# A change to a kernel

A Trainium2 kernel in Tile for eight cores. Each change is traced through the code before it is run; then its result is given, and at the end why.

## The inputs

From the reference program:

~~~python
kernel_name = 'mk_flamingo_gated_d1_seqx_r4_14b053'
~~~

The reference program's inputs, by name, type and shape, before any split over the cores:

~~~text
x: bfloat16 [32, 100, 256]
ctx_1024: bfloat16 [32, 361, 256]
g_xattn: bfloat16 [1]
g_ffn: bfloat16 [1]
L0_xattn_Wq: bfloat16 [256, 256]
L0_xattn_bq: bfloat16 [256]
L0_xattn_Wk: bfloat16 [256, 256]
L0_xattn_bk: bfloat16 [256]
L0_xattn_Wv: bfloat16 [256, 256]
L0_xattn_bv: bfloat16 [256]
L0_xattn_Wo: bfloat16 [256, 256]
L0_xattn_bo: bfloat16 [256]
L0_ffn_gate_weight: bfloat16 [8, 256]
L0_ffn_gate_bias: bfloat16 [8]
L0_ffn_up_weights: bfloat16 [8, 128, 256]
L0_ffn_down_weights: bfloat16 [8, 256, 128]
L0_ffn_shared_up_weight: bfloat16 [512, 256]
L0_ffn_shared_down_weight: bfloat16 [256, 512]
~~~

## The kernel

This version passes the check below.

~~~python
import numpy as np
import ml_dtypes
import concourse.tile as tile
from concourse import bass, mybir
BF = mybir.dt.bfloat16
F32 = mybir.dt.float32
ACT = mybir.ActivationFunctionType
ALU = mybir.AluOpType
AX = mybir.AxisListType
EIGHT = ("core_a", "core_b", "hbm")
GROUPS = [list(range(8))]
NB, SQ, SK, D, H = 4, 100, 361, 256, 16
KT = ((0, 121), (121, 120), (241, 120))
TT = ((0, 96), (96, 96), (192, 96), (288, 112))
def input_shard_spec():
    return {
        "x": (EIGHT, None, None),
        "ctx_1024": (EIGHT, None, None),
        "L0_ffn_up_weights": (EIGHT, None, None),
        "L0_ffn_down_weights": (EIGHT, None, None),
        "L0_ffn_shared_up_weight": (("core_a", "core_b"), "hbm"),
        "L0_ffn_shared_down_weight": ("hbm", ("core_a", "core_b")),
    }
def kernel(tc, ins, outs):
    nc = tc.nc
    out = outs[0].rearrange("b s d -> (b s) d").rearrange("(r t) d -> r t d", r=8)
    x = ins["x"].rearrange("b s d -> (b s) d")
    ctx = ins["ctx_1024"].rearrange("b s d -> (b s) d")
    ident_np = np.eye(128, dtype=np.float32).astype(ml_dtypes.bfloat16)
    p32 = np.arange(128) % 32
    mask_np = np.stack([(p32 < 16) * 0.25, (p32 >= 16) * 0.25], 1).astype(np.float32)
    rmask_np = (np.arange(128)[:, None] // 32 == np.arange(4)[None, :]).astype(np.float32)
    rmask_d = nc.inline_tensor(rmask_np, name="rmask_c")
    ident_d = nc.inline_tensor(ident_np, name="ident_c")
    mask_d = nc.inline_tensor(mask_np, name="mask_c")
    with (
        tc.sbuf_pool(name="const", bufs=1) as cp,
        tc.sbuf_pool(name="work", bufs=2) as wp,
        tc.sbuf_pool(name="pp", bufs=3) as ppool,
        tc.psum_pool(name="scp", bufs=4) as scp,
        tc.psum_pool(name="avp", bufs=1) as avp,
        tc.psum_pool(name="gpp", bufs=3) as gpp,
    ):
        def gp(shape, dt=F32):
            return gpp.tile(shape, dt, name="gp", tag="gp")
        def sp(shape, dt=F32):
            return scp.tile(shape, dt, name="sc", tag="sc")
        xall = cp.tile([128, 4, D], BF, name="xall")
        xq = cp.tile([100, 4, D], BF, name="xq")
        cg = [cp.tile([128, 3, D], BF, name=f"ctx{g}") for g in range(4)]
        wk, wq, wv, wo = (cp.tile([128, 2, D], BF, name=n) for n in ("wk", "wq", "wv", "wo"))
        ident = cp.tile([128, 128], BF, name="ident")
        mask = cp.tile([128, 2], F32, name="mask")
        rmask = cp.tile([128, 4], F32, name="rmask")
        bqk = cp.tile([128, 4], BF, name="bqk")
        gts = cp.tile([128, 2], BF, name="gts")
        gbias = cp.tile([128, 8], BF, name="gbias")
        wup = cp.tile([128, D], BF, name="wup")
        wdn = cp.tile([128, 2, 128], BF, name="wdn")
        wsu = cp.tile([128, 128], BF, name="wsu")
        wsd = cp.tile([128, 128], BF, name="wsd")
        gw = cp.tile([8, D], BF, name="gw")
        bvp = cp.tile([128, 2], BF, name="bvp")
        bor = cp.tile([1, D], BF, name="bor")
        def ctx_load(eng, g):
            if g < 3:
                eng.dma_start(out=cg[g][:], in_=ctx[g * 384:(g + 1) * 384, :].rearrange("(t p) d -> p t d", p=128))
            else:
                eng.dma_start(out=cg[3][:, 0:2, :], in_=ctx[1152:1408, :].rearrange("(t p) d -> p t d", p=128))
                eng.dma_start(out=cg[3][0:36, 2, :], in_=ctx[1408:1444, :])
        def w_load(eng, t, name):
            eng.dma_start(out=t[:], in_=ins[name].rearrange("(k p) d -> p k d", p=128))
        nc.sync.dma_start(out=xq[:, 0, :], in_=x[0:100, :])
        ctx_load(nc.scalar, 0)
        nc.scalar.preload_act_table_set("natural_log_exp_and_others")
        nc.sync.dma_start(out=ident[:], in_=ident_d[:, :])
        w_load(nc.sync, wk, "L0_xattn_Wk")
        w_load(nc.sync, wq, "L0_xattn_Wq")
        nc.gpsimd.dma_start(out=mask[:], in_=mask_d[:, :])
        nc.sync.dma_start(out=bqk[:, 2:4], in_=ins["L0_xattn_bk"].rearrange("(k p) -> p k", p=128))
        nc.sync.dma_start(out=bqk[:, 0:2], in_=ins["L0_xattn_bq"].rearrange("(k p) -> p k", p=128))
        w_load(nc.sync, wv, "L0_xattn_Wv")
        ctx_load(nc.sync, 1)
        nc.sync.dma_start(out=xq[:, 1:4, :], in_=x[100:400, :].rearrange("(t p) d -> p t d", p=100))
        nc.sync.dma_start(out=wup[:], in_=ins["L0_ffn_up_weights"].rearrange("e i h -> (e i) h"))
        nc.sync.dma_start(out=wdn[:], in_=ins["L0_ffn_down_weights"].rearrange("e (k p) i -> p (e k) i", p=128))
        nc.sync.dma_start(out=wsu[:], in_=ins["L0_ffn_shared_up_weight"][:, :])
        nc.sync.dma_start(out=wsd[:], in_=ins["L0_ffn_shared_down_weight"][:, :])
        ctx_load(nc.sync, 2)
        ctx_load(nc.sync, 3)
        for u in range(2):
            for c in range(2):
                r0 = c * 128 + u * 64
                nc.sync.dma_start(out=wo[c * 64:c * 64 + 64, u, :], in_=ins["L0_xattn_Wo"][r0:r0 + 64, :])
                nc.gpsimd.dma_start(out=bvp[c * 64:c * 64 + 64, u:u + 1], in_=ins["L0_xattn_bv"][r0:r0 + 64][:, None])
        nc.sync.dma_start(out=xall[:96, 0:3, :], in_=x[0:288, :].rearrange("(t p) d -> p t d", p=96))
        nc.sync.dma_start(out=xall[:112, 3, :], in_=x[288:400, :])
        nc.gpsimd.dma_start(out=bor[:], in_=ins["L0_xattn_bo"][None, :])
        nc.gpsimd.dma_start(out=gts[:, 0:1], in_=ins["g_xattn"][None, :].to_broadcast([128, 1]))
        nc.gpsimd.dma_start(out=gts[:, 1:2], in_=ins["g_ffn"][None, :].to_broadcast([128, 1]))
        nc.gpsimd.dma_start(out=gbias[:], in_=ins["L0_ffn_gate_bias"][None, :].to_broadcast([128, 8]))
        nc.gpsimd.dma_start(out=gw[:], in_=ins["L0_ffn_gate_weight"][:, :])
        nc.gpsimd.dma_start(out=rmask[:], in_=rmask_d[:, :])
        ones = cp.tile([128, 2, 32], BF, name="ones")
        nc.vector.memset(ones[:], 0.0)
        nc.vector.memset(ones[:, 0, 0:16], 1.0)
        nc.vector.memset(ones[:, 1, 16:32], 1.0)
        onerow = cp.tile([1, 128], BF, name="onerow")
        nc.vector.memset(onerow[:], 1.0)
        vz = cp.tile([128, 12, 8, 64], BF, name="vz")
        vzu = vz[:].rearrange("p a h e -> p (a h e)").bitcast(mybir.dt.uint32)
        for j in range(4):
            nc.gpsimd.memset(vzu[:, j * 768:(j + 1) * 768], 0)
        onecol = cp.tile([128, 1], BF, name="onecol")
        nc.gpsimd.memset(onecol[:], 1.0)
        epst = cp.tile([128, 1], F32, name="epst")
        nc.vector.memset(epst[:], 1e-5)
        sent = cp.tile([128, 4, 32], F32, name="sent")
        nc.gpsimd.memset(sent[:], 3.0e38)
        sfp = cp.tile([128, 4, 2, 8], F32, name="sfp")
        nc.gpsimd.memset(sfp[:], -3.0e38)
        def ln_stats(src, n, st, mv, rs):
            nc.vector.bn_stats(out=st[:n], in_=src)
            nc.vector.bn_aggr(out=mv[:n], in_=st[:n])
            nc.scalar.activation(rs[:n], mv[:n, 1:2], ACT.Ln, bias=epst[:n])
            nc.scalar.activation(rs[:n], rs[:n], ACT.Exp, scale=-0.5)
        def ln_apply(src, n, dst, st, mv, rs):
            nc.vector.tensor_scalar(out=dst, in0=src, scalar1=mv[:n, 0:1], scalar2=rs[:n], op0=ALU.subtract, op1=ALU.mult)
        def layernorm(src, n, dst):
            t = [wp.tile([128, w], F32, name=f"ln{w}", bufs=4) for w in (6, 2, 1)]
            ln_stats(src, n, *t)
            ln_apply(src, n, dst, *t)
        tg = cp.tile([128, 2], F32, name="tg")
        xnT = cp.tile([128, 2, 400], BF, name="xnT")
        xns = [cp.tile([128, D], BF, name=f"xn{i}") for i in range(4)]
        qb = cp.tile([128, 2, 2, 400], BF, name="qb")
        def ln1_t(i):
            ps = gp([128, 2, 128], BF)
            for k in range(2):
                nc.tensor.transpose(ps[:, k, 0:100], xns[i][:100, k * 128:(k + 1) * 128], ident[:100, :100])
            nc.vector.tensor_copy(xnT[:, :, i * 100:i * 100 + 100], ps[:, :, 0:100])
        def qproj(lo, hi):
            for c in range(2):
                ps = gp([128, hi - lo])
                for k in range(2):
                    nc.tensor.matmul(ps[:], wq[:, k, c * 128:(c + 1) * 128], xnT[:, k, lo:hi], start=k == 0, stop=k == 1)
                nc.vector.scalar_tensor_tensor(
                    out=qb[:, c, :, lo:hi], in0=ps[:].unsqueeze(1).to_broadcast([128, 2, hi - lo]), scalar=bqk[:, c:c + 1],
                    in1=mask[:].unsqueeze(2).to_broadcast([128, 2, hi - lo]), op0=ALU.add, op1=ALU.mult)
        ctxT = cp.tile([128, 2, 1444], BF, name="ctxT")
        def ctx_group0():
            for k in range(2):
                ps = gp([128, 384], BF)
                for t in range(3):
                    nc.tensor.transpose(ps[:, t * 128:(t + 1) * 128], cg[0][:, t, k * 128:(k + 1) * 128], ident[:])
                if k == 0:
                    nc.vector.tensor_copy(ctxT[:, k, 0:384], ps[:])
                else:
                    nc.scalar.copy(ctxT[:, k, 0:384], ps[:])
        def ctx_group(g):
            w = 384 if g < 3 else 292
            ps = gp([128, 2, 384], BF)
            for t in range(3):
                n = min(128, w - t * 128)
                for k in range(2):
                    nc.tensor.transpose(ps[:, k, t * 128:t * 128 + n], cg[g][:n, t, k * 128:(k + 1) * 128], ident[:n, :n])
            nc.vector.tensor_copy(ctxT[:, :, g * 384:g * 384 + w], ps[:, :, 0:w])
        kT = cp.tile([128, 2, 1444], BF, name="kT")
        def kproj(b, c):
            if True:
                ps = gp([128, SK])
                for k in range(2):
                    nc.tensor.matmul(ps[:], wk[:, k, c * 128:(c + 1) * 128], ctxT[:, k, b * SK:(b + 1) * SK], start=k == 0, stop=k == 1)
                if c == 0 or b == 0:
                    nc.scalar.activation(kT[:, c, b * SK:(b + 1) * SK], ps[:], ACT.Identity, bias=bqk[:, 2 + c:3 + c])
                else:
                    nc.vector.tensor_scalar(out=kT[:, c, b * SK:(b + 1) * SK], in0=ps[:], scalar1=bqk[:, 2 + c:3 + c], scalar2=None, op0=ALU.add)
        def vproj(b, js):
            if True:
                ps = gp([128, len(js), D])
                for jj, j in enumerate(js):
                    k0, kn = KT[j]
                    for k in range(2):
                        nc.tensor.matmul(ps[:kn, jj, :], ctxT[:, k, b * SK + k0:b * SK + k0 + kn], wv[:, k, :], start=k == 0, stop=k == 1)
                kn = KT[js[0]][1]
                src = ps[:kn].rearrange("p j (h a d) -> p (j h) a d", h=8, a=2)
                dst = vz[:kn, b * 3 + js[0]:b * 3 + js[0] + len(js)].rearrange("p j h e -> p (j h) e")
                base = dst[:, :, 0:16]
                dst4 = bass.AP(tensor=base.tensor, offset=base.offset, ap=[base.ap[0], base.ap[1], [48, 2], base.ap[2]])
                nc.vector.tensor_copy(dst4, src)
        attnT = cp.tile([128, 2, 400], BF, name="attnT")
        live = {}
        def scores(m):
            b, j = m // 3, m % 3
            k0, kn = KT[j]
            scs = [sp([128, 512]) for _ in range(4)]
            p = ppool.tile([128, 4, 400], BF, name="p")
            for c in range(2):
                for i in range(4):
                    r = 32 * i
                    nc.tensor.matmul(
                        scs[i][:kn, c * 200:(c + 1) * 200],
                        kT[r:r + 32, c, b * SK + k0:b * SK + k0 + kn],
                        qb[r:r + 32, c, :, b * SQ:(b + 1) * SQ],
                        start=True, stop=True)
            for i in range(4):
                nc.scalar.activation(p[:kn, i], scs[i][:kn, 0:400], ACT.Exp)
            live[m] = p
        def avstep(m):
            b, j = m // 3, m % 3
            kn = KT[j][1]
            p = live.pop(m)
            if j == 0:
                live["av"] = avp.tile([128, 512], F32, name="av")
            av = live["av"]
            for u in range(2):
                for z in range(2):
                    for ab in range(2):
                        for c in range(2):
                            for i in range(2):
                                q = 32 * (2 * c + i)
                                o = av[q:q + 32, z * 256 + u * 100:z * 256 + u * 100 + 100]
                                w = vz[:kn, b * 3 + j, c * 4 + 2 * u + i, ab * 32:ab * 32 + 32] if z == 0 else ones[:kn, ab, :]
                                nc.tensor.matmul(o, w, p[:kn, 2 * u + i, c * 200 + ab * 100:c * 200 + ab * 100 + 100],
                                                 start=(j == 0 and u == 0 and z == 0 and ab == 0),
                                                 stop=(j == 2 and ab == 1), skip_group_check=True)
            if j == 2:
                lz = wp.tile([128, 200], F32, name="lz")
                rz = wp.tile([128, 200], F32, name="rz")
                nc.scalar.activation(lz[:], av[:, 256:456], ACT.Ln)
                nc.scalar.activation(rz[:], lz[:], ACT.Exp, scale=-1.0)
                nc.vector.tensor_tensor(out=attnT[:, :, b * SQ:(b + 1) * SQ], in0=av[:, 0:200].rearrange("p (u q) -> p u q", u=2),
                                        in1=rz[:].rearrange("p (u q) -> p u q", u=2), op=ALU.mult)
                okm = wp.tile([128, 200], BF, name="okm")
                lz2 = wp.tile([128, 200], F32, name="lz2")
                nc.gpsimd.tensor_tensor(out=lz2[:], in0=lz[:], in1=lz[:], op=ALU.mult)
                nc.gpsimd.tensor_scalar(out=okm[:], in0=lz2[:], scalar1=1600.0, scalar2=None, op0=ALU.is_le)
                live["okm"] = okm
        def flag(b):
            ps = gp([1, 200])
            nc.tensor.matmul(ps[:], onecol[:], live.pop("okm")[:], start=True, stop=True)
            cnt = wp.tile([1, 201], F32, name="cnt")
            nc.scalar.activation(cnt[:, 0:200], ps[:], ACT.Identity, accum_out=cnt[:, 200:201])
            fi = wp.tile([1, 1], mybir.dt.int32, name="fi")
            nc.scalar.copy(fi[:], cnt[:, 200:201])
            live["fi"] = fi
        def load_flag():
            return nc.values_load(live.pop("fi")[:],
                                  skip_runtime_bounds_check_because="a count of at most 128 * 200 that is only compared")
        qm = cp.tile([128, 4, 4, SQ], BF, name="qm")
        vc = cp.tile([128, 3, 4, 4, 16], BF, name="vc")
        oall = cp.tile([SQ, 16, 16], BF, name="oall")
        oper = cp.tile([SQ, 2, 128], BF, name="oper")
        def exact_attention(b):
            qs = slice(b * SQ, (b + 1) * SQ)
            for r4 in range(4):
                nc.vector.tensor_scalar(out=qm[:, :, r4, :], in0=qb[:, :, :, qs].rearrange("p c a q -> p (c a) q"),
                                        scalar1=rmask[:, r4:r4 + 1], scalar2=None, op0=ALU.mult)
            for j, (k0, kn) in enumerate(KT):
                for ab in range(2):
                    nc.vector.tensor_copy(vc[:kn, j, ab:4:2, :, :],
                                          vz[:kn, b * 3 + j, :, ab * 48:ab * 48 + 16].rearrange("p (c r) d -> p c r d", c=2))
            for c in range(2):
                with tc.For_i(c * 8, c * 8 + 8) as h:
                    ps = gp([SQ, SK])
                    nc.tensor.matmul(ps[:], qm[:].rearrange("p a r q -> p (a r) q")[:, bass.ds(h, 1), :],
                                     kT[:, c, b * SK:(b + 1) * SK], start=True, stop=True)
                    nm = wp.tile([SQ, 2], F32, name="nm", bufs=1)
                    nc.vector.tensor_reduce(out=nm[:, 0:1], in_=ps[:], axis=AX.X, op=ALU.max, negate=True)
                    pex = wp.tile([SQ, SK], BF, name="pex", bufs=1)
                    nc.scalar.activation(pex[:], ps[:], ACT.Exp, bias=nm[:, 0:1], accum_out=nm[:, 1:2])
                    pt = gp([128, 3, SQ], BF)
                    pts = wp.tile([128, 3, SQ], BF, name="pts", bufs=1)
                    for j, (k0, kn) in enumerate(KT):
                        nc.tensor.transpose(pt[:kn, j, :], pex[:, k0:k0 + kn], ident[:SQ, :SQ])
                        nc.vector.tensor_copy(pts[:kn, j, :], pt[:kn, j, :])
                    po = gp([SQ, 16])
                    for j, (k0, kn) in enumerate(KT):
                        nc.tensor.matmul(po[:], pts[:kn, j, :], vc[:kn, j].rearrange("p a r d -> p (a r) d")[:, bass.ds(h, 1), :],
                                         start=j == 0, stop=j == 2)
                    nc.vector.reciprocal(nm[:, 1:2], nm[:, 1:2])
                    nc.vector.tensor_scalar(out=oall[:, bass.ds(h, 1), :], in0=po[:].unsqueeze(1), scalar1=nm[:, 1:2], scalar2=None, op0=ALU.mult)
            for u in range(2):
                for c in range(2):
                    nc.vector.tensor_copy(
                        oper[:, u, c * 64:c * 64 + 64].rearrange("q (i a d) -> q a i d", i=2, a=2),
                        oall[:, c * 8:c * 8 + 8, :].rearrange("q (a v i) d -> q a v i d", a=2, v=2)[:, :, u])
            pt = gp([128, 2, SQ], BF)
            for u in range(2):
                nc.tensor.transpose(pt[:, u, :], oper[:, u, :], ident[:SQ, :SQ])
            nc.vector.tensor_copy(attnT[:, :, qs], pt[:])
        fmine = cp.tile([128, 768], BF, name="fmine")
        fall = cp.tile([128, 8, 768], BF, name="fall")
        gT = cp.tile([128, 2, 8], BF, name="gT")
        bias = cp.tile([128, D], F32, name="bias")
        xb = cp.tile([128, 4, D], F32, name="xb")
        def ffn_weights():
            ps = gp([128, 768], BF)
            for k in range(2):
                nc.tensor.transpose(ps[:, k * 128:(k + 1) * 128], wup[:, k * 128:(k + 1) * 128], ident[:])
                nc.tensor.transpose(ps[:, 384 + k * 128:384 + (k + 1) * 128], wdn[:, k, :], ident[:])
            nc.tensor.transpose(ps[:, 256:384], wsu[:], ident[:])
            nc.tensor.transpose(ps[:, 640:768], wsd[:], ident[:])
            nc.vector.tensor_copy(fmine[:], ps[:])
            with tc.collective(replica_groups=GROUPS, shared_outs=[fall[:]], sems=1) as cc:
                inc = cc.remote_dma_broadcast_einops(fall[:], fmine[:], remote_sem=cc.sems[0], repeat="R p f -> S p R f")
                cc.wait_inc(cc.sems[0], 16, acquire=[fall[:]])
        def ffn_consts():
            ps = gp([128, 2, 8], BF)
            for k in range(2):
                nc.tensor.transpose(ps[:, k, :], gw[:, k * 128:(k + 1) * 128], ident[:8, :8])
            nc.vector.tensor_copy(gT[:], ps[:])
            bvb = cp.tile([128, 2, 128], BF, name="bvb")
            nc.vector.tensor_copy(bvb[:], bvp[:].unsqueeze(2).to_broadcast([128, 2, 128]))
            ps = gp([128, D])
            for u in range(2):
                nc.tensor.matmul(ps[:], bvb[:, u, :], wo[:, u, :], start=u == 0, stop=False)
            nc.tensor.matmul(ps[:], onerow[:], bor[:], start=False, stop=True)
            nc.vector.tensor_scalar(out=bias[:], in0=ps[:], scalar1=tg[:, 0:1], scalar2=None, op0=ALU.mult)
            for i, (t0, n) in enumerate(TT):
                nc.gpsimd.tensor_tensor(out=xb[:n, i, :], in0=xall[:n, i, :], in1=bias[:n], op=ALU.add)
        mine = cp.tile([128, 4, D], BF, name="mine")
        bank = gp
        def ffn(i, redo=False):
            t0, n = TT[i]
            gp = sp if i == 3 and not redo else bank
            if i < 3:
                with tc.If(load_flag() < 25600, preferred_fallthrough_block=False):
                    exact_attention(i)
            x1 = wp.tile([128, D], F32, name="x1", bufs=4)
            ps = gp([128, D])
            for u in range(2):
                nc.tensor.matmul(ps[:n], attnT[:, u, t0:t0 + n], wo[:, u, :], start=u == 0, stop=u == 1)
            nc.vector.scalar_tensor_tensor(out=x1[:n], in0=ps[:n], scalar=tg[:n, 0:1], in1=xb[:n, i, :], op0=ALU.mult, op1=ALU.add)
            xn = wp.tile([128, D], BF, name="xn2")
            layernorm(x1[:n], n, xn[:n])
            yield
            ps = gp([128, 2, 128], BF)
            for k in range(2):
                nc.tensor.transpose(ps[:, k, 0:n], xn[:n, k * 128:(k + 1) * 128], ident[:n, :n])
            xT = wp.tile([128, 2, 128], BF, name="xT")
            nc.vector.tensor_copy(xT[:, :, 0:n], ps[:, :, 0:n])
            yield
            lg = gp([128, 8])
            for k in range(2):
                nc.tensor.matmul(lg[:n], xT[:, k, 0:n], gT[:, k, :], start=k == 0, stop=k == 1)
            sc = wp.tile([128, 8], F32, name="rsc")
            nc.scalar.activation(sc[:n], lg[:n], ACT.Exp, scale=-1.0)
            nc.vector.tensor_scalar(out=sc[:n], in0=sc[:n], scalar1=1.0, scalar2=None, op0=ALU.add)
            nc.vector.reciprocal(sc[:n], sc[:n])
            sf = sfp[:, i]
            nc.vector.tensor_tensor(out=sf[:n, :, 0:4], in0=sc[:n].rearrange("p (g e) -> p g e", g=2), in1=gbias[:n].rearrange("p (g e) -> p g e", g=2), op=ALU.add)
            t8 = wp.tile([128, 2, 8], F32, name="t8")
            for g in range(2):
                nc.vector.max(out=t8[:n, g, :], in_=sf[:n, g, :])
            gs = wp.tile([128, 2], F32, name="gs")
            nc.vector.tensor_tensor(out=gs[:n], in0=t8[:n, :, 0], in1=t8[:n, :, 1], op=ALU.add)
            mk = wp.tile([128, 8], F32, name="mk")
            for g in range(2):
                nc.vector.scalar_tensor_tensor(out=mk[:n, g * 4:g * 4 + 4], in0=gs[:n, 0:1].to_broadcast([n, 4]), scalar=gs[:n, 1:2],
                                               in1=sf[:n, g, 0:4], op0=ALU.is_ge if g == 0 else ALU.is_lt, op1=ALU.mult)
            m8 = sent[:, i]
            nc.vector.max(out=m8[:n, 0:8], in_=mk[:n])
            rp = wp.tile([128, 8], F32, name="rp")
            nc.vector.match_replace(out=rp[:n], in_to_replace=m8[:n].rearrange("p (a b) -> p a b", b=8)[:, :, 0:2], in_values=mk[:n], imm_value=-3.0e38)
            w8 = wp.tile([128, 8], F32, name="w8")
            ws = wp.tile([128, 1], F32, name="ws")
            nc.vector.scalar_tensor_tensor(out=w8[:n], in0=rp[:n], scalar=-3.0e38, in1=sc[:n], op0=ALU.is_equal, op1=ALU.mult, accum_out=ws[:n])
            nc.vector.tensor_scalar(out=ws[:n], in0=ws[:n], scalar1=1e-20, scalar2=0.4, op0=ALU.add, op1=ALU.mult)
            nc.vector.reciprocal(ws[:n], ws[:n])
            cw = wp.tile([128, 8], BF, name="cw")
            nc.vector.tensor_scalar(out=cw[:n], in0=w8[:n], scalar1=ws[:n], scalar2=None, op0=ALU.mult)
            rs = []
            for g in range(3):
                ps = gp([128, 4, 128])
                for e in range(4):
                    for k in range(2):
                        lw = fall[:, g * 4 + e, k * 128:(k + 1) * 128] if g < 2 else fall[:, 2 * e + k, 256:384]
                        nc.tensor.matmul(ps[:, e, 0:n], lw, xT[:, k, 0:n], start=k == 0, stop=k == 1)
                r = wp.tile([128, 4, 128], BF, name="r", bufs=6)
                nc.scalar.activation(r[:, :, 0:n], ps[:, :, 0:n], ACT.Relu)
                rr = wp.tile([128, 4, 128], BF, name="rr", bufs=6)
                if i == 3:
                    nc.scalar.activation(rr[:, :, 0:n], r[:, :, 0:n], ACT.Square)
                else:
                    nc.gpsimd.tensor_tensor(out=rr[:, :, 0:n], in0=r[:, :, 0:n], in1=r[:, :, 0:n], op=ALU.mult)
                rs.append(rr)
                yield
            r2 = []
            for g in range(2):
                pc = gp([128, 4, 128])
                for e in range(4):
                    nc.tensor.matmul(pc[:, e, 0:n], cw[:n, g * 4 + e:g * 4 + e + 1].to_broadcast([n, 128]), ident[:n, :n], start=True, stop=True)
                t = wp.tile([128, 4, 128], BF, name="r2", bufs=4)
                nc.vector.tensor_tensor(out=t[:, :, 0:n], in0=rs[g][:, :, 0:n], in1=pc[:, :, 0:n], op=ALU.mult)
                r2.append(t)
            r2.append(rs[2])
            yield
            ps = gp([128, D])
            for gi, g in enumerate((2, 0, 1)):
                if gi == 1 or (gi == 2 and i == 2):
                    yield
                if gi == 1:
                    if i == 3 and not redo:
                        ok = load_flag()
                for e in range(4):
                    rw_ = fall[:, g * 4 + e, 384:640] if g < 2 else fall[:, 2 * e:2 * e + 2, 640:768]
                    nc.tensor.matmul(ps[:n], r2[g][:, e, 0:n], rw_, start=(gi == 0 and e == 0), stop=(gi == 2 and e == 3))
            nc.vector.scalar_tensor_tensor(out=mine[:n, i, :], in0=ps[:n], scalar=tg[:n, 1:2], in1=x1[:n], op0=ALU.mult, op1=ALU.add)
            if i == 3 and not redo:
                with tc.If(ok < 25600, preferred_fallthrough_block=False):
                    exact_attention(i)
                    for _ in ffn(i, True):
                        pass
            yield
        gens = [ffn(i) for i in range(4)]
        F = lambda i: lambda: next(gens[i])
        C = lambda g: lambda: ctx_group(g)
        K = lambda b: lambda: (kproj(b, 0), kproj(b, 1))
        V = lambda b: lambda: (vproj(b, (0,)), vproj(b, (1, 2)))
        T = lambda i: lambda: ln1_t(i)
        W = lambda w: lambda: dmf(w)
        X = lambda b: lambda: flag(b)
        plan = [
            [K(1), ffn_weights, T(1)],
            [V(1), lambda: qproj(100, 200), T(2), T(3)],
            [C(2), lambda: qproj(200, 400), ffn_consts],
            [X(0), K(2), W(768)],
            [F(0), V(2), W(512)],
            [F(0), C(3), W(256), F(0), F(0), F(0)],
            [X(1), K(3), W(512), F(0)],
            [F(1), V(3), F(0), F(0)],
            [F(1), W(512), F(1), F(1), F(1)],
            [X(2), W(1024), F(1)],
            [F(2)],
            [F(1), W(512), F(3), F(2), F(2)],
            [F(1), F(2), F(3), F(2), X(3), F(3), F(3), F(2), F(3), F(2), F(2), F(3), F(2), F(3), F(3)],
        ]
        with tc.manual_schedule(engines={mybir.EngineType.PE, mybir.EngineType.Activation, mybir.EngineType.DVE}):
            warm = cp.tile([128, 512], BF, name="warm")
            nc.vector.memset(warm[:], 0.0)
            wps = avp.tile([128, 512], F32, name="av")
            def dm(k, w=512):
                for _ in range(k):
                    nc.tensor.matmul(wps[:, 0:w], warm[:, 0:128], warm[:, 0:w], start=True, stop=True)
            dm(6)
            layernorm(xq[:, 0, :], 100, xns[0][:100])
            ctx_group0()
            ln1_t(0)
            dm(1)
            kproj(0, 0)
            kproj(0, 1)
            qproj(0, 100)
            dm(2)
            scores(0)
            vproj(0, (0,))
            vproj(0, (1, 2))
            ctx_group(1)
        with tc.manual_schedule(engines={mybir.EngineType.PE}):
            def dmf(w):
                ps = gp([128, 512])
                while w > 0:
                    k = min(w, 512)
                    nc.tensor.matmul(ps[:, 0:k], warm[:, 0:128], warm[:, 0:k], start=True, stop=True)
                    w -= k
            for i in range(1, 4):
                layernorm(xq[:, i, :], 100, xns[i][:100])
            nc.scalar.activation(tg[:], gts[:], ACT.Exp, scale=2.0)
            nc.vector.tensor_scalar(out=tg[:], in0=tg[:], scalar1=1.0, scalar2=None, op0=ALU.add)
            nc.vector.reciprocal(tg[:], tg[:])
            nc.vector.tensor_scalar(out=tg[:], in0=tg[:], scalar1=-2.0, scalar2=1.0, op0=ALU.mult, op1=ALU.add)
            for m in range(12):
                if m < 11:
                    scores(m + 1)
                avstep(m)
                for f in plan[m]:
                    f()
            for f in plan[12]:
                f()
        every = [cp.tile([128, 8, D], BF, name=f"every{i}") for i in range(4)]
        parts = [(i, 0, n) for i, (t0, n) in enumerate(TT[:3])] + [(3, 0, 64), (3, 64, TT[3][1])]
        with tc.collective(replica_groups=GROUPS, shared_outs=[e[:] for e in every], sems=5) as cc:
            for k, (i, lo, hi) in enumerate(parts):
                cc.remote_dma_broadcast_einops(every[i][lo:hi], mine[lo:hi, i, :], remote_sem=cc.sems[k], repeat="R p f -> S p R f")
            for k, (i, lo, hi) in enumerate(parts):
                cc.wait_inc(cc.sems[k], 16, acquire=[every[i][lo:hi]])
        for i, lo, hi in parts:
            t0 = TT[i][0]
            nc.sync.dma_start(out=out[:, t0 + lo:t0 + hi, :].rearrange("r p d -> p r d"), in_=every[i][lo:hi])
~~~

## The check

Each version is built for the chip and then run in the instruction-level simulator with its race detector on. The run must end, and the outputs must be finite and agree with the reference within bounds. A version can fail by a data race, a semaphore race, a deadlock, NaN or inf, wrong values, a read of memory that it has not written, or a refusal by the build. The simulator fills memory that was never written with NaN and refuses most reads of bytes that still belong to an earlier tile. Tile gives a tile its slot at its first write; tiles of one tag take their slots in the order in which the code first writes them, while other ready work may be reordered; a deadlock over slots is found when the kernel is built.

## Change 1, to the kernel above

~~~diff
--- before.py
+++ after.py
@@ -425,7 +425,7 @@
             [K(1), ffn_weights, T(1)],
             [V(1), lambda: qproj(100, 200), T(2), T(3)],
             [C(2), lambda: qproj(200, 400), ffn_consts],
-            [X(0), K(2), W(768)],
+            [X(0), K(2)],
             [F(0), V(2), W(512)],
             [F(0), C(3), W(256), F(0), F(0), F(0)],
             [X(1), K(3), W(512), F(0)],
@@ -433,8 +433,8 @@
             [F(1), W(512), F(1), F(1), F(1)],
             [X(2), W(1024), F(1)],
             [F(2)],
-            [F(1), W(512), F(3), F(2), F(2)],
-            [F(1), F(2), F(3), F(2), X(3), F(3), F(3), F(2), F(3), F(2), F(2), F(3), F(2), F(3), F(3)],
+            [F(1), F(2), F(3), F(2)],
+            [F(1), F(2), F(2), X(3), F(3), F(3), F(2), F(3), F(3), F(2), F(2), F(3), F(2), F(3), F(3)],
         ]
         with tc.manual_schedule(engines={mybir.EngineType.PE, mybir.EngineType.Activation, mybir.EngineType.DVE}):
             warm = cp.tile([128, 512], BF, name="warm")
~~~

### Trace

1. Hunks.
 - Hunk 1, `plan[3]`: `W(768)` is dropped. It touches PSUM tag "gp" (3 slots) and reads `warm`.
 - Hunk 2, `plan[11]`: `W(512)` is dropped and the list becomes F(1), F(2), F(3), F(2).
 - Hunk 2, `plan[12]`: the list becomes F1, F2, F2, X3, F3, F3, F2, F3, F3, F2, F2, F3, F2, F3, F3. Tags touched by order: "gp", "sc", and, among others, the `wp` tags xn2, xT, cw, rr, r2, fi, cnt.

2. Does anything consume a removed W? `dmf` does `ps = gp([128, 512])` and writes it with `start=True, stop=True`. Nothing reads that `ps`, and no semaphore or `live` key is set. `warm` still has its memset and its other users. Removal only takes away slot allocations and PE time.

3. Does each generator still end exactly? Yields in `ffn`: after layernorm, after xT, three in the `g` loop, one after r2, one at `gi == 1`, one at `gi == 2` for i == 2 only, and the last. That is 8 nexts for i = 0, 1, 3 and 9 for i = 2.
 - F(1): one in plan 7, four in plan 8, one in plan 9 make 6; plan 11 gives 7, plan 12 gives 8.
 - F(2): plan 10 gives 1, plan 11 gives 2 and 3, plan 12 gives 4, 5, 6, 7, 8, 9.
 - F(3): plan 11 gives 1; plan 12 gives 2, 3, 4, 5, 6, 7, 8.
 No StopIteration arises, and every `mine[:n, i, :]` is written before the collective.

4. Does a flag reach the wrong popper? `load_flag` pops `live["fi"]`. X(2) in plan 9 sets it and F(2) next 1 in plan 10 pops it. `avstep(11)` sets `live["okm"]` before plan 11; X(3) in plan 12 pops it and sets fi. F(3) loads only at `gi == 1` after the yield, which is next 8, the last entry. X(3) precedes it, and nothing pops in between.

5. Can "gp" deadlock under the fixed PE order? F(1) next 7 opens `ps`, writes gi = 0 and yields, so it holds one of three slots until F(1) next 8, first in plan 12. In between come F(2) next 2 (one transpose tile, read by `tensor_copy`) and F(2) next 3 (`lg`, read by the Exp, then one `ps`, read by Relu). F(3) next 1 has `gp = sp`. Those three tiles pass through two free slots, each reader needing nothing PE issues later. The old list put four allocations in that window, W included.

6. Late window: F(2) next 6 allocates two `pc`, both read by the DVE multiply. Next 7 opens `ps`, held through next 8, F(3) next 6 and F(2) next 9. F(3) next 6 draws both `pc` from "sc", so "gp" sees no other request while it is held. F(3) next 7 holds one of four "sc" slots, and `scores(11)` finished issuing at m = 10. The redo branch uses `bank` after F(2) is closed, so `exact_attention`'s ps, pt and po have three slots.

7. SBUF slots, order by order.
 - xn2 (2): F2 written at next 1, F3 at its next 1 after F2 has been read at next 2.
 - xT (2): F1's last read is next 5 in plan 8; F2 and F3 take the two.
 - cw (2): F2's is read at next 6, F3's at next 6; no third until redo.
 - rr (6): F1's `rs[2]` is last read by the gi = 0 matmuls of next 7, before F2 next 3. F2 and F3 then fill six.
 - r2 (4): F1's pair is last read in next 8, before F2 next 6. F2's pair and F3's pair at its next 6 make four, F2's last read following in next 9.
 No write waits for a read issued behind it.

8. Can F(2) nexts 4 and 5 read early? They use xT written at next 2, and `fall`, acquired by `cc.wait_inc(cc.sems[0], 16, acquire=[fall[:]])` in plan 0. F(3) next 1 reads `attnT[:, u, 288:400]`, whose producers are `avstep(8)`, `avstep(11)` and the plan 10 branch, all earlier in code. Tile derives the waits from the accesses.

9. PSUM accumulation: could interleaving break the open group of F(1) `ps`? On trn2 the Trainium skill's PSUM page says a `first_mm` clears bits over the whole bank it writes, on the 32-partition quadrants that the matmul writes. Each "gp" tile is padded to one bank, so F(2)'s start matmuls land in other banks while `ps` is live. The open group of F(2) is likewise alone in its bank.

10. Weighing: only dummy work and issue order change. The riskiest item is F(1)'s `ps` held across F(2) nexts 2 and 3 with three slots; it closes with `F(1)` first in `plan[12]` and readers that free the other two. No fault found, so the forecast is a pass.

Verdict before the run: it passes the check (chance of passing: 96 in 100).

### Result

The version passed the check.

## Why change 1 passed

A near version deadlocked:

~~~text
concourse.bass_interp.DeadlockException: Deadlock detected!
Tile gp_1847 (needed by I-1824, BassTileConditionalBlock from kernel.py::411) is waiting for a slot of tag 'gp' (without tag= or offset=, a tile's tag is its name) of pool 'gpp' (bufs=3); only 1 of that tag's slots is held (by gp_1780), but this control-flow block can't start until as many are free as its body uses.
If the tiles on a line above must be live at the same time, raise bufs= for their tag or give some of them another tag.
Core 0, ins I-2019, InstMatmult from kernel.py::408 deadlocked waiting for instruction I-1824, BassTileConditionalBlock from kernel.py::411 to start in instruction I-2019
[cut]
~~~

From that version to this one:

~~~diff
--- before.py
+++ after.py
@@ -426,5 +426,5 @@
             [V(1), lambda: qproj(100, 200), T(2), T(3)],
             [C(2), lambda: qproj(200, 400), ffn_consts],
-            [X(0), K(2), W(768)],
+            [X(0), K(2)],
             [F(0), V(2), W(512)],
             [F(0), C(3), W(256), F(0), F(0), F(0)],
@@ -434,6 +434,6 @@
             [X(2), W(1024), F(1)],
             [F(2)],
-            [F(1), W(512), F(3), F(2), F(2)],
-            [F(1), F(2), F(2), X(3), F(3), F(3), F(3), F(3), F(2), F(2), F(2), F(3), F(3), F(3), F(2)],
+            [F(1), F(2), F(3), F(2)],
+            [F(1), F(2), F(2), X(3), F(3), F(3), F(2), F(3), F(3), F(2), F(2), F(3), F(2), F(3), F(3)],
         ]
         with tc.manual_schedule(engines={mybir.EngineType.PE, mybir.EngineType.Activation, mybir.EngineType.DVE}):
~~~

`exact_attention(3)` and the redo `ffn` sit inside `with tc.If(ok < 25600, ...)` in F(3) next 8, and draw on the three-slot tag "gp". The message gives the rule: a control-flow block "can't start until as many are free as its body uses". With one slot held and two free it still could not start, so its body needs all three. It must therefore not stand inside another generator's open accumulation in a "gp" tile.

F(2) is the hazard. It opens its output `ps` from "gp" at next 7 and closes it only at next 9, because `if gi == 1 or (gi == 2 and i == 2): yield` gives i == 2 an extra stop.

The near version's `plan[12]` ends F(2), F(2), F(2), F(3), F(3), F(3), F(2). These are F(2) nexts 6 to 8, F(3) nexts 6 to 8, then F(2) next 9. The block thus came before the matmuls that close F(2)'s `ps`, and `manual_schedule` fixes that order on PE. The message fits: one slot is held, by gp_1780, and F(2)'s `ps` is the only "gp" tile with uses still to come after the block. Counted back from the diff's line 426, line 411 is `with tc.If(ok < 25600, ...)` and line 408 is the output matmul, which after the block only F(2) next 9 issues. Matmul I-2019, from line 408, waits for block I-1824 to start.

The passing list ends F(2), F(2), F(3), F(2), F(3), F(3). F(2) next 9 precedes F(3) nexts 7 and 8, so "gp" can drain before the block. F(3)'s own `ps` comes from "sc" through `gp = sp if i == 3 and not redo else bank`. The removed W entries are dummy matmuls that nothing reads. The near version's `plan[3]` and `plan[11]` are those of the first kernel, which passes, so its fault lies in `plan[12]`.

On a chip. No chip run of this version is shown, and a pass in the simulator leaves that open.

The trace in hindsight. The forecast was right. Step 6 decided it: it placed the redo branch "after F(2) is closed" and gave `exact_attention` its three "gp" slots. It did not spell out the stronger rule in the message, that the block waits for as many free slots as its body uses before it starts.

Recounted: 8 nexts for i = 0, 1 and 3, 9 for i = 2; three "gp" tiles in the F(1) window against four before.

The pass settles the slot questions of steps 5 to 7 for this order. No step rested on left-out lines.

To carry over. When reordering interleaved generators under a fixed PE order, check each conditional block against accumulators of the same PSUM tag still open across a yield: the matmuls that close them must come before a block whose body needs all of that tag's slots.
